# Separate dense-work schedules for the first and the last pass of the attention loop

A Trainium2 kernel in raw Bass, reviewed for correctness before it was run.

## The reference

~~~python
import numpy as np
import jax
import jax.numpy as jnp
def _softmax(x, axis=-1):
    return jax.nn.softmax(x, axis=axis)
def _gelu(x):
    return jax.nn.gelu(x, approximate=True)
def _silu(x):
    return jax.nn.silu(x)
def _sigmoid(x):
    return jax.nn.sigmoid(x)
def _layernorm(x, axis=-1, eps=1e-05):
    m = jnp.mean(x, axis=axis, keepdims=True)
    v = jnp.var(x, axis=axis, keepdims=True)
    return (x - m) / jnp.sqrt(v + eps)
def _scatter_add(tgt, idx, src, axis=0):
    return tgt.at[idx].add(src)
def _segment_sum(src, seg, n):
    return jax.ops.segment_sum(src, seg, n)
kernel_name = 'mk_vit_tower_cls_d1_tok_img768_r4_731d1c'
def setup_inputs(seed: int=0):
    np.random.seed(seed)
    _w = jnp.asarray
    def _rec_inputs():
        import jax
        import jax.numpy as jnp
        _rk = jax.random.key(seed)
        x = 7.57192e-06 + 1.00007 * jax.random.normal(jax.random.fold_in(_rk, 1), (32, 64, 64, 3), jnp.float32)
        cls_tok = 0.02 * jax.random.normal(jax.random.fold_in(_rk, 5), (1, 1, 192), jnp.float32)
        return (x, cls_tok)
    x, cls_tok = _rec_inputs()
    def _L0_tok_setup():
        import jax, jax.numpy as jnp
        import numpy as np
        PATCH_SIZES = (8, 16, 32)
        PROJ_DIM = 192
        C = 3
        def _extract_patches(images, p):
            B, H, W, Cc = images.shape
            nh, nw = (H // p, W // p)
            x = images.reshape(B, nh, p, nw, p, Cc)
            x = x.transpose(0, 1, 3, 2, 4, 5)
            return x.reshape(B, nh * nw, p * p * Cc)
        key = jax.random.key(seed)
        ks = jax.random.split(key, 1 + 2 * len(PATCH_SIZES))
        images = jax.random.normal(ks[0], (64, 224, 224, C), dtype=jnp.float32)
        inp = {'images': images}
        for i, p in enumerate(PATCH_SIZES):
            k_in = p * p * C
            scale = 1.0 / np.sqrt(k_in)
            inp[f'W{i}'] = jax.random.uniform(ks[1 + 2 * i], (k_in, PROJ_DIM), dtype=jnp.float32, minval=-scale, maxval=scale)
            inp[f'b{i}'] = jnp.zeros((PROJ_DIM,), dtype=jnp.float32)
        return inp
    _L0_tok_all = _L0_tok_setup()
    _L0_tok_in = {k: v for k, v in _L0_tok_all.items() if k in ('W0', 'b0', 'W1', 'b1', 'W2', 'b2')}
    del _L0_tok_all
    def _L0_attn_setup():
        import jax, jax.numpy as jnp
        import numpy as np
        B, T, D = (2, 512, 192)
        H, K, V = (8, 64, 96)
        F = 32
        def positional_features(positions, feature_size, seq_length):
            nb = feature_size // 2
            pow_rate = np.exp(np.log(seq_length + 1) / nb).astype(np.float32)
            center_widths = pow_rate ** jnp.arange(1, nb + 1, dtype=jnp.float32) - 1.0
            emb = (center_widths[None, :] > jnp.abs(positions)[:, None]).astype(jnp.float32)
            return jnp.concatenate([emb, jnp.sign(positions)[:, None] * emb], axis=-1)
        def relative_shift(x):
            b, h, t1, t2 = x.shape
            x = jnp.pad(x, ((0, 0), (0, 0), (0, 0), (1, 0)))
            x = x.reshape(b, h, t2 + 1, t1)[:, :, 1:, :].reshape(b, h, t1, t2)
            return x[..., :(t2 + 1) // 2]
        key = jax.random.key(seed)
        ks = jax.random.split(key, 9)
        w = lambda k, shape: jax.random.normal(k, shape, jnp.float32) * 0.02
        return {'x': jax.random.normal(ks[0], (B, T, D), jnp.float32), 'Wq': w(ks[1], (D, H * K)), 'Wk': w(ks[2], (D, H * K)), 'Wv': w(ks[3], (D, H * V)), 'Wrk': w(ks[4], (F, H * K)), 'r_w_bias': w(ks[5], (H, K)), 'r_r_bias': w(ks[6], (H, K)), 'Wo': w(ks[7], (H * V, D)), 'bo': jnp.zeros((D,), jnp.float32)}
    _L0_attn_all = _L0_attn_setup()
    _L0_attn_in = {k: v for k, v in _L0_attn_all.items() if k in ('Wq', 'Wk', 'Wv', 'Wrk', 'r_w_bias', 'r_r_bias', 'Wo', 'bo')}
    del _L0_attn_all
    def _L0_ffn_setup():
        import jax, jax.numpy as jnp
        import numpy as np
        B, S, D_IN, D_HID, D_OUT = (32, 128, 192, 768, 192)
        key = jax.random.key(seed)
        k1, k2, k3, k4 = jax.random.split(key, 4)
        init_k = float(np.sqrt(1.0 / D_IN))
        init_k2 = float(np.sqrt(1.0 / D_HID))
        x = jax.random.normal(k1, (B, S, D_IN), dtype=jnp.float32)
        in_weight = jax.random.uniform(k2, (D_HID, D_IN), dtype=jnp.float32, minval=-init_k, maxval=init_k)
        in_bias = jax.random.uniform(k3, (D_HID,), dtype=jnp.float32, minval=-init_k, maxval=init_k)
        out_weight = jax.random.uniform(k4, (D_HID, D_OUT), dtype=jnp.float32, minval=-init_k2, maxval=init_k2)
        return {'x': x, 'in_weight': in_weight, 'in_bias': in_bias, 'out_weight': out_weight}
    _L0_ffn_all = _L0_ffn_setup()
    _L0_ffn_in = {k: v for k, v in _L0_ffn_all.items() if k in ('in_weight', 'in_bias', 'out_weight')}
    del _L0_ffn_all
    return {'x': x, 'cls_tok': cls_tok, 'L0_tok_W0': _L0_tok_in['W0'], 'L0_tok_b0': _L0_tok_in['b0'], 'L0_tok_W1': _L0_tok_in['W1'], 'L0_tok_b1': _L0_tok_in['b1'], 'L0_tok_W2': _L0_tok_in['W2'], 'L0_tok_b2': _L0_tok_in['b2'], 'L0_attn_Wq': _L0_attn_in['Wq'], 'L0_attn_Wk': _L0_attn_in['Wk'], 'L0_attn_Wv': _L0_attn_in['Wv'], 'L0_attn_Wrk': _L0_attn_in['Wrk'], 'L0_attn_r_w_bias': _L0_attn_in['r_w_bias'], 'L0_attn_r_r_bias': _L0_attn_in['r_r_bias'], 'L0_attn_Wo': _L0_attn_in['Wo'], 'L0_attn_bo': _L0_attn_in['bo'], 'L0_ffn_in_weight': _L0_ffn_in['in_weight'], 'L0_ffn_in_bias': _L0_ffn_in['in_bias'], 'L0_ffn_out_weight': _L0_ffn_in['out_weight']}
def reference(x, cls_tok, L0_tok_W0, L0_tok_b0, L0_tok_W1, L0_tok_b1, L0_tok_W2, L0_tok_b2, L0_attn_Wq, L0_attn_Wk, L0_attn_Wv, L0_attn_Wrk, L0_attn_r_w_bias, L0_attn_r_r_bias, L0_attn_Wo, L0_attn_bo, L0_ffn_in_weight, L0_ffn_in_bias, L0_ffn_out_weight):
    import jax
    import jax.numpy as jnp
    def _L0_tok_ref(images, W0, b0, W1, b1, W2, b2):
        import jax, jax.numpy as jnp
        import numpy as np
        PATCH_SIZES = (8, 16, 32)
        PROJ_DIM = 192
        C = 3
        def _extract_patches(images, p):
            B, H, W, Cc = images.shape
            nh, nw = (H // p, W // p)
            x = images.reshape(B, nh, p, nw, p, Cc)
            x = x.transpose(0, 1, 3, 2, 4, 5)
            return x.reshape(B, nh * nw, p * p * Cc)
        Ws = (W0, W1, W2)
        bs = (b0, b1, b2)
        outs = []
        for p, W, b in zip(PATCH_SIZES, Ws, bs):
            patches = _extract_patches(images, p)
            outs.append(jnp.einsum('bnk,kd->bnd', patches, W) + b)
        return jnp.concatenate(outs, axis=1)
    def _L0_attn_ref(x, Wq, Wk, Wv, Wrk, r_w_bias, r_r_bias, Wo, bo):
        import jax, jax.numpy as jnp
        import numpy as np
        B, T, D = (2, 512, 192)
        H, K, V = (8, 64, 96)
        F = 32
        def positional_features(positions, feature_size, seq_length):
            nb = feature_size // 2
            pow_rate = np.exp(np.log(seq_length + 1) / nb).astype(np.float32)
            center_widths = pow_rate ** jnp.arange(1, nb + 1, dtype=jnp.float32) - 1.0
            emb = (center_widths[None, :] > jnp.abs(positions)[:, None]).astype(jnp.float32)
            return jnp.concatenate([emb, jnp.sign(positions)[:, None] * emb], axis=-1)
        def relative_shift(x):
            b, h, t1, t2 = x.shape
            x = jnp.pad(x, ((0, 0), (0, 0), (0, 0), (1, 0)))
            x = x.reshape(b, h, t2 + 1, t1)[:, :, 1:, :].reshape(b, h, t1, t2)
            return x[..., :(t2 + 1) // 2]
        b, t, _ = x.shape
        q = (x @ Wq).reshape(b, t, H, K).transpose(0, 2, 1, 3) * K ** (-0.5)
        k = (x @ Wk).reshape(b, t, H, K).transpose(0, 2, 1, 3)
        v = (x @ Wv).reshape(b, t, H, V).transpose(0, 2, 1, 3)
        content = jnp.einsum('bhtk,bhsk->bhts', q + r_w_bias[None, :, None, :], k)
        positions = jnp.arange(-t + 1, t, dtype=jnp.float32)
        pos_emb = positional_features(positions, F, t)
        r_k = (pos_emb @ Wrk).reshape(2 * t - 1, H, K)
        rel = jnp.einsum('bhtk,rhk->bhtr', q + r_r_bias[None, :, None, :], r_k)
        rel = relative_shift(rel)
        attn = jax.nn.softmax(content + rel, axis=-1)
        out = jnp.einsum('bhts,bhsv->bhtv', attn, v)
        out = out.transpose(0, 2, 1, 3).reshape(b, t, H * V)
        return out @ Wo + bo
    def _L0_ffn_ref(x, in_weight, in_bias, out_weight):
        import jax, jax.numpy as jnp
        import numpy as np
        B, S, D_IN, D_HID, D_OUT = (32, 128, 192, 768, 192)
        lead = x.shape[:-1]
        xt = x.reshape(-1, in_weight.shape[1])
        h = jax.nn.gelu(jnp.einsum('td,hd->th', xt, in_weight) + in_bias, approximate=False)
        out = jnp.einsum('th,ho->to', h, out_weight)
        return out.reshape(*lead, out_weight.shape[1])
    h = _L0_tok_ref(x, L0_tok_W0, L0_tok_b0, L0_tok_W1, L0_tok_b1, L0_tok_W2, L0_tok_b2)
    h = jnp.concatenate([jnp.broadcast_to(cls_tok, (h.shape[0], 1, h.shape[2])), h], axis=1)
    h = h + _L0_attn_ref(_layernorm(h, axis=-1), L0_attn_Wq, L0_attn_Wk, L0_attn_Wv, L0_attn_Wrk, L0_attn_r_w_bias, L0_attn_r_r_bias, L0_attn_Wo, L0_attn_bo)
    h = h + _L0_ffn_ref(_layernorm(h, axis=-1), L0_ffn_in_weight, L0_ffn_in_bias, L0_ffn_out_weight)
    return h
_drawn_inputs = setup_inputs
def setup_inputs(seed=0):
    import zlib
    import numpy as np
    out = dict(_drawn_inputs(seed))
    spreads = {'L0_tok_b0': (0.0, 0.1),
     'L0_tok_b1': (0.0, 0.1),
     'L0_tok_b2': (0.0, 0.1),
     'L0_attn_bo': (0.0, 0.1)}
    factors = {'cls_tok': 6.264,
     'L0_attn_Wq': 8.0,
     'L0_attn_Wk': 8.0,
     'L0_attn_Wrk': 8.0,
     'L0_attn_r_w_bias': 8.0,
     'L0_attn_r_r_bias': 8.0}
    for name, (base, spread) in spreads.items():
        noise = np.random.default_rng([zlib.crc32(name.encode()), seed]).standard_normal(out[name].shape)
        drawn = base * np.exp(spread * noise) if base else spread * noise
        out[name] = jnp.asarray(drawn.astype(out[name].dtype))
    for name, factor in factors.items():
        out[name] = (out[name] * factor).astype(out[name].dtype)
    return out
~~~

## The kernel before

This version passed the check below.

Parts that the change does not touch are left out, as marked.

~~~python
from contextlib import ExitStack
import numpy as np
import concourse.bass as bass
from concourse import mybir
F32 = mybir.dt.float32
F32R = mybir.dt.float32r
ALU = mybir.AluOpType
ACT = mybir.ActivationFunctionType
AX = mybir.AxisListType
B, IMG, CH = 32, 64, 3
D = 192
H, KD, VD, RF = 8, 64, 96, 32
OC = H * VD // 128
HID = 768
PATCHES = (8, 16, 32)
GRIDS = tuple(IMG // p for p in PATCHES)
FIRST_TOKEN = (1, 1 + GRIDS[0] ** 2, 1 + GRIDS[0] ** 2 + GRIDS[1] ** 2)
T = FIRST_TOKEN[2] + GRIDS[2] ** 2
EPS = 1e-5
QSCALE = KD ** -0.5
KC = 2
DK = D // KC
G = 4
NQ = B // G
NT = G * T
TILE = 114
TILES = [(j * TILE, min(TILE, NT - j * TILE)) for j in range(-(-NT // TILE))]
V_MOVES = [(j, slice(a - t0, b - t0), i, slice(a - i * T, b - i * T)) for j, (t0, rows) in enumerate(TILES)
           for i in range(G) for a, b in [(max(t0, i * T), min(t0 + rows, (i + 1) * T))] if a < b]
HH = H // 2
HALVES = 2 * G
HT = HH * T
J = 4
RG = -(-T // J)
RWIN = 2 * T - 1
OQ = OC // 2 * 4
RBATCH = 4
RBATCHES = -(-RG // RBATCH)
HB = H * G
QM = H * KD // 128
MH = HID // 128
PIX = PATCHES[0] ** 2 * CH
SUB = (PATCHES[2] // PATCHES[0]) ** 2
NB = B * GRIDS[2] ** 2
FINE = GRIDS[0] ** 2
TOK_TILES = ([("fine", i) for i in range(10, 16)] + [("mid", t) for t in range(4)] + [("large", 0)]
             + [("fine", i) for i in range(10)])
TOK_SIZE = {"fine": 0, "mid": 1, "large": 2}
LATE = 5 * G
REST = TOK_TILES.index(("fine", 2))
FIRST_MID, LARGE = TOK_TILES.index(("mid", 0)), TOK_TILES.index(("large", 0))
KA, KB = 128, D - 128
WQ, WK, WV, WIN = 0, H * KD, 2 * H * KD, 2 * H * KD + H * VD
WCOLS = WIN + HID
WIDE_GROUPS = ((WQ, WV), (WV, WIN), (WIN, WCOLS))
RING = 4
PRE_ORDER = ([("xt", k) for k in range(KC)] + [("qk", m) for m in range(4)] + [("qk", 4), ("u", 0), ("qk", 5), ("u", 1)]
             + [("rel", r) for r in range(RBATCHES)] + [("qk", m) for m in range(6, 2 * QM)]
             + [("v", n) for n in range(2 * len(TILES))])
PRE_N = {use: n for n, use in enumerate(PRE_ORDER)}
PRE_USES = len(PRE_ORDER)
POST_WO, POST_XT, POST_UP, POST_DOWN = 0, 3, 5, 5 + MH
POST_USES = POST_DOWN + 3
LAG_SUMS, LAG_PROBS, LAG_VALUES = 1, 2, 3
GELU_SLOT = 6
PLAN = {
    (0, 0): [("v", 0), ("norm1", 0)],
    (0, 1): [("v", 1)],
    (0, 2): [("norm1", 1)],
    (1, 0): [("v", 2)],
    (1, 2): [("xt", 0)],
    (2, 0): [("qk", 0), ("qk", 1)],
    (2, 1): [("qk", 2), ("qk", 3)],
    (2, 2): [("qk", 4), ("u", 0)],
    (3, 0): [("qk", 5)],
    (3, 1): [("u", 1), ("wo", 0)],
    (4, 0): [("wo", 1)],
    (4, 1): [("rel", 0), ("rel", 1)],
    (4, 2): [("wo", 2), ("norm2", 0)],
    (5, 0): [("rel", 2), ("rel", 3), ("norm2", 1)],
    (5, 1): [("rel", 4), ("rel", 5), ("bias", 0)],
    (5, 2): [("x2t", 0)],
    (6, 0): [("qk", 6)],
    (6, 1): [("up", 0), ("up", 1)],
    (6, 2): [("up", 2), ("up", 3)],
    (7, 0): [("up", 4), ("up", 5), ("qk", 7)],
    (7, 1): [("down", 0), ("down", 1)],
    (7, 2): [("down", 2)],
}
TAIL_WO = {0: 0, 2: 1}
OF_POST = ("wo", "norm2", "x2t", "up", "down")
assert PRE_N["qk", QM - 1] % 2 == PRE_N["u", 0] % 2 == PRE_N["u", 1] % 2 != PRE_N["rel", 0] % 2
assert PRE_USES % 2 == 0 and POST_USES % 2 == 0
def positional_windows():
    nb = RF // 2
    rate = np.exp(np.log(T + 1) / nb).astype(np.float32)
    widths = rate ** np.arange(1, nb + 1, dtype=np.float32) - np.float32(1)
    pos = np.arange(RWIN)[None, :] - np.arange(J)[:, None] - (T - 1)
    inside = (widths[None, :, None] > np.abs(pos)[:, None, :]).astype(np.float32)
    signed = np.sign(pos)[:, None, :] * inside
    return np.concatenate([inside, signed], axis=1).reshape(J * RF, RWIN).astype(np.float32)
def build(nc, ins, out):
    with ExitStack() as ctx:
        def sb(name, shape, dtype=F32):
            return ctx.enter_context(nc.sbuf_tensor(name, shape, dtype))
        def psum(name):
            return ctx.enter_context(nc.psum_tensor(name, [128, 512], F32))
        def sem(name):
            return ctx.enter_context(nc.semaphore(name))
        b_tok = sb("b_tok", [128, 3, D])
        w_hi = sb("w_hi", [128, WCOLS], F32R)
        w_lo = sb("w_lo", [128, WCOLS], F32R)
        w_bhi = sb("w_bhi", [128, WCOLS], F32R)
        w_blo = sb("w_blo", [128, WCOLS], F32R)
        w_rkt = sb("w_rkt", [128, HH, RF])
        rw_bias = sb("rw_bias", [128, QM])
        rr_bias = sb("rr_bias", [128, QM])
        r_diff = sb("r_diff", [128, QM])
        w_o = sb("w_o", [128, OC, D])
        b_o = sb("b_o", [128, D])
        b_in = sb("b_in", [128, MH])
        w_out = sb("w_out", [128, MH, D])
        ident = sb("ident", [128, 128])
        windows = sb("windows", [J * RF, RWIN])
        u_bias = sb("u_bias", [J * RF, H])
        zeros_bf = sb("zeros_bf", [128, 128], mybir.dt.bfloat16)
        neg_half = sb("neg_half", [128, 3])
        eps = sb("eps", [128, 3])
        spare = sb("spare", [1, 2])
        arena_v = sb("arena_v", [128, 2 * G * H * VD])
        v_sb = arena_v[:, :].rearrange("p (r i h v) -> p r i h v", r=2, i=G, h=H)
        w_tok2 = arena_v[0:DK, 0:KC * SUB * D].rearrange("p (k s d) -> p k s d", k=KC, s=SUB)
        arena_r = sb("arena_r", [128, 2 * HB * T])
        rel_sb = arena_r[:, :].rearrange("p (r n t) -> p r n t", r=2, n=HB)
        pix = arena_r[0:DK, 0:KC * SUB * NB].rearrange("p (k s n) -> p k s n", k=KC, s=SUB)
        k_sb = sb("k_sb", [128, 2, QM, NT])
        arena_k = k_sb[:, :, :, :].rearrange("p r m n -> p (r m n)")
        w_tok0 = arena_k[0:DK, 0:KC * D].rearrange("p (k d) -> p k d", k=KC)
        w_tok1 = arena_k[0:DK, KC * D:5 * KC * D].rearrange("p (k s d) -> p k s d", k=KC, s=4)
        arena_p = sb("arena_p", [128, max(3 * RING * HT, len(TOK_TILES) * D)])
        tok_sb = arena_p[:, 0:len(TOK_TILES) * D].rearrange("p (r d) -> p r d", r=len(TOK_TILES))
        hid = sb("hid", [128, MH, NT])
        pix_rest = hid[0:DK, :, :].rearrange("p m n -> p (m n)")[:, 0:KC * (B - LATE) * FINE].rearrange(
# ... lines 144 to 183 left out
        h_dram = nc.dram_tensor("h_scratch", (B, T, D), F32, kind="Internal").ap()
        h_rows = h_dram.rearrange("b t d -> (b t) d")
        out_rows = out.rearrange("b t d -> (b t) d")
        ld = {n: sem("ld_" + n) for n in (
            "w0", "fine", "late", "pix", "w1", "w2", "btok", "qk", "v", "u", "rwb", "o", "in", "bin", "out", "const")}
        tok_mm = sem("tok_mm")
        tok_add = sem("tok_add")
        fine_wr = sem("fine_wr")
        coarse_wr = sem("coarse_wr")
        first_wr = sem("first_wr")
        cls_wr = sem("cls_wr")
        cleared = sem("cleared")
        w_hi_done = sem("w_hi_done")
        w_split = sem("w_split")
        diff_done = sem("diff_done")
        x_hi_done = sem("x_hi_done")
        x2_hi_done = sem("x2_hi_done")
        u_mm = sem("u_mm")
        u_ready = sem("u_ready")
        h_ld = [sem("h_ld0"), sem("h_ld1")]
        hbo_done = sem("hbo_done")
        ln1_step = sem("ln1_step")
        ln2_step = sem("ln2_step")
        ln1_rstd_step = sem("ln1_rstd_step")
        ln2_rstd_step = sem("ln2_rstd_step")
        pre_full = [sem("pre_full0"), sem("pre_full1")]
        pre_evac = [sem("pre_evac0"), sem("pre_evac1")]
        post_full = [sem("post_full0"), sem("post_full1")]
        post_evac = [sem("post_evac0"), sem("post_evac1")]
        st_full = [sem("st_full0"), sem("st_full1")]
        st_evac = [sem("st_evac0"), sem("st_evac1")]
        s_full = [sem("s_full0"), sem("s_full1")]
        s_evac = [sem("s_evac0"), sem("s_evac1")]
        max_done = sem("max_done")
        exp_done = sem("exp_done")
        sum_done = sem("sum_done")
        recip_done = sem("recip_done")
        probn_done = sem("probn_done")
        pt_full, pt_evac = sem("pt_full"), sem("pt_evac")
        ot_full, ot_evac = sem("ot_full"), sem("ot_evac")
        v_moved = sem("v_moved")
        y_out = sem("y_out")
        block = ctx.enter_context(nc.Block())
        def wait(eng, s, value):
            if isinstance(value, int) and value <= 0:
                return
            eng.wait_ge(s, value)
        def pre_count(q, n):
            return q * (PRE_USES // 2) + (n // 2 + 1)
        def post_count(q, n):
            return q * (POST_USES // 2) + (n // 2 + 1)
        def lagged(q, par, slot, lag):
            if slot >= lag:
                return None if isinstance(q, int) and q == NQ else (q, par, slot - lag, q * HALVES + (slot - lag))
            if isinstance(q, int) and q == 0:
                return None
            k = slot - lag + HALVES
            return (q - 1, 1 - par, k, q * HALVES + (slot - lag))
        def image(where):
            q, _, k, _ = where
            return q * G + k // 2, k % 2
        def ring(where):
            return where[2] % RING
        def dense(work, q, par, slot, part, pre, post):
            for kind, n in PLAN.get((slot, part), ()):
                if kind not in work:
                    continue
                if kind == "v":
                    work[kind](q, par, n)
                elif kind in OF_POST and post:
                    work[kind](q - 1, 1 - par, n)
                elif kind not in OF_POST and pre:
                    work[kind](q + 1, 1 - par, n)
        def rel_copies(par, r):
            bank = pre_ps[PRE_N["rel", r] % 2]
            first = r * RBATCH
            whole = min(RBATCH, T // J - first)
            pairs = [(rel_sb[0:T, par, :, J * first:J * (first + whole)].rearrange("p n (g j) -> p n g j", j=J),
                      bank[0:T, 0:whole * J * HB].rearrange("p (g j n) -> p n g j", g=whole, j=J))]
            if first + whole < min(first + RBATCH, RG):
                js = T - J * (first + whole)
                pairs.append((rel_sb[0:T, par, :, J * (first + whole):T],
                              bank[0:T, whole * J * HB:(whole * J + js) * HB].rearrange("p (j n) -> p n j", j=js)))
            return pairs
        def passes(eng, iteration, tail):
            iteration(0, 0, pre=True, post=False)
            with eng.Fori(1, NQ - 1, 2) as q:
                iteration(q, 1, pre=True, post=True)
                iteration(q + 1, 0, pre=True, post=True)
            iteration(NQ - 1, 1, pre=False, post=True)
            tail(NQ, 0)
        @block.sync
        def _(sp):
            def load_weights(name, c0, c1):
                sp.dma_start(w_a_raw[:, c0:c1], ins["w_a"][:, c0:c1]).then_inc(ld[name], 16)
                sp.dma_start(w_b_raw[:, c0:c1], ins["w_b"][:, c0:c1]).then_inc(ld[name], 16)
            sp.dma_start(w_tok0, ins["w0"]).then_inc(ld["w0"], 16)
            sp.dma_start(pix_rest, ins["pix_fine"][:, :, LATE * FINE:]).then_inc(ld["fine"], 16)
            sp.dma_start(b_tok[:, :, :], ins["b_tok"]).then_inc(ld["btok"], 16)
            sp.dma_start(w_tok1, ins["w1"]).then_inc(ld["w1"], 16)
            for k in range(KC):
                sp.dma_start(pix[:, k], ins["pix"][:, k]).then_inc(ld["pix"], 16)
            sp.dma_start(pix_late, ins["pix_fine"][:, :, 0:LATE * FINE]).then_inc(ld["late"], 16)
            for k in range(KC):
                sp.dma_start(w_tok2[:, k], ins["w2"][:, k]).then_inc(ld["w2"], 16)
            sp.dma_start(w_rkt[:, :, :], ins["w_rkt"]).then_inc(ld["u"], 16)
            sp.dma_start(rr_bias[:, :], ins["rr_bias"]).then_inc(ld["u"], 16)
            sp.dma_start(rw_bias[:, :], ins["rw_bias"]).then_inc(ld["rwb"], 16)
            sp.dma_start(ident[:, :], ins["ident"]).then_inc(ld["const"], 16)
            sp.dma_start(windows[:, :], ins["windows"]).then_inc(ld["const"], 16)
            sp.dma_start(b_o[:, :], ins["b_o"]).then_inc(ld["const"], 16)
            load_weights("qk", WQ, WV)
            load_weights("v", WV, WIN)
            sp.dma_start(w_o[:, :, :], ins["w_o"]).then_inc(ld["o"], 16)
            load_weights("in", WIN, WCOLS)
            sp.dma_start(b_in[:, :], ins["b_in"]).then_inc(ld["bin"], 16)
            sp.dma_start(w_out[:, :, :], ins["w_out"]).then_inc(ld["out"], 16)
            def load_quad(q, par):
                wait(sp, ln1_step, (q - 1) * 9)
                wait(sp, hbo_done, q - 1)
                for j, (t0, rows) in enumerate(TILES):
                    sp.dma_start(h_in[0:rows, par, j, :],
                                 h_rows[bass.ds(q * NT + t0, rows), :]).then_inc(h_ld[par], 16)
            def move_values(q, par):
                wait(sp, ot_full, (q - 1) * HALVES + 1)
                for move, (j, rows, img, tokens) in enumerate(V_MOVES):
                    if move == 0 or V_MOVES[move - 1][0] < j:
# ... lines 311 to 349 left out
        def _(pool):
# ... lines 351 to 357 left out
            def split(group):
                c0, c1 = WIDE_GROUPS[group]
                for part, (raw, hi, lo) in enumerate(((w_a_raw, w_hi, w_lo), (w_b_raw, w_bhi, w_blo))):
                    pool.wait_ge(w_hi_done, 2 * group + part + 1)
                    nc.gpsimd.tensor_tensor(lo[:, c0:c1], raw[:, c0:c1], hi[:, c0:c1].bitcast(F32),
                                            ALU.subtract).then_inc(w_split, 1)
            def bias(q, par, _):
                pool.wait_ge(h_ld[par], (q - par) * 24 + 48)
                wait(pool, post_evac[0], post_count(q - 2, POST_WO + 2))
# ... lines 367 to 384 left out
            work = {
                "norm1": lambda q, par, part: part or rstd(q, ln1_step, ln1_rstd_step, ln1_mv, ln1_rstd),
                "norm2": lambda q, par, part: part or rstd(q, ln2_step, ln2_rstd_step, ln2_mv, ln2_rstd),
                "bias": bias,
            }
            def iteration(q, par, pre, post):
                for slot in range(HALVES):
                    dense(work, q, par, slot, 0, pre, post)
                    dense(work, q, par, slot, 1, pre, post)
                    normalize(lagged(q, par, slot, LAG_SUMS))
                    dense(work, q, par, slot, 2, pre, post)
            def tail(q, par):
                for slot in range(LAG_SUMS):
                    normalize(lagged(q, par, slot, LAG_SUMS))
                work["norm2"](q - 1, 1 - par, 0)
            split(0)
            split(1)
            work["norm1"](0, 0, 0)
            pool.wait_ge(tok_mm, len(TOK_TILES))
            nc.gpsimd.memset(u_diag[:, :, :, :, :], 0.0).then_inc(cleared, 1)
            pool.wait_ge(ld["const"], 48)
            bias(0, 0, 0)
            split(2)
            passes(pool, iteration, tail)
        @block.tensor
        def _(pe):
            def bias_products():
# ... lines 412 to 420 left out
                last.then_inc(u_mm, 1)
            for i, (kind, t) in enumerate(TOK_TILES):
                if i == 0:
                    pe.wait_ge(ld["w0"], 16)
# ... lines 425 to 428 left out
                if i == LARGE:
                    bias_products()
                    pe.wait_ge(ld["w2"], 32)
                if kind == "fine":
                    if i == LARGE + 1:
                        pe.wait_ge(ld["late"], 16)
                    source, c = (pix_late, 2 * t * FINE) if 2 * t < LATE else (pix_rest, (2 * t - LATE) * FINE)
                    products = [(source[:, k, c:c + 128], w_tok0[:, k, :]) for k in range(KC)]
                elif kind == "mid":
                    yb, xb = divmod(t, 2)
                    products = [(pix[:, k, (2 * yb + ya) * 4 + 2 * xb + xa, :], w_tok1[:, k, 2 * ya + xa, :])
                                for ya in range(2) for xa in range(2) for k in range(KC)]
                else:
                    products = [(pix[:, k, s, :], w_tok2[:, k, s, :]) for k in range(KC) for s in range(SUB)]
                wait(pe, tok_add, i - len(tok_ps) + 1)
# ... lines 444 to 447 left out
            def pre_use(q, n):
                wait(pe, pre_evac[n % 2], q * (PRE_USES // 2) + n // 2)
                return pre_ps[n % 2]
            def xt(q, par, _):
                pe.wait_ge(ln1_step, (q + 1) * 9)
                banks = [pre_use(q, PRE_N["xt", k]) for k in range(KC)]
                for k, (row, rows) in enumerate(((0, KA), (KA, KB))):
                    bank = banks[k]
                    for j, (t0, tokens) in enumerate(TILES):
                        last = nc.tensor.transpose(bank[0:rows, t0:t0 + tokens], xn[0:tokens, j, row:row + rows],
                                                   ident[0:tokens, 0:tokens])
                    last.then_inc(pre_full[PRE_N["xt", k] % 2], 1)
            def qk(q, par, m):
                n = PRE_N["qk", m]
                c = WQ + m * 128
                bank = pre_use(q, n)
                if m == 0:
                    for k in range(KC):
                        pe.wait_ge(pre_evac[PRE_N["xt", k] % 2], pre_count(q, PRE_N["xt", k]))
                passes_of = [(w_hi, x_hi), (w_hi, x_lo), (w_lo, x_hi), (w_bhi, x_b), (w_blo, x_b)]
                for i, (w, x) in enumerate(passes_of):
# ... lines 469 to 483 left out
            def u(q, par, half):
                n = PRE_N["u", half]
                bank = pre_use(q, n)
                m = QM - 2
                pe.wait_ge(pre_evac[PRE_N["qk", m] % 2], pre_count(q, PRE_N["qk", m]))
                nc.tensor.ldweights(zeros_bf[:, :], tile_position=(0, 0))
                p = KD * half
# ... lines 491 to 497 left out
                last.then_inc(pre_full[n % 2], 1)
            def rel(q, par, r):
                n = PRE_N["rel", r]
                bank = pre_use(q, n)
                if r == 0:
# ... lines 503 to 510 left out
            def content(where):
# ... lines 512 to 515 left out
                if k == 0:
                    for m in (2 * QM - 2, 2 * QM - 1):
                        pe.wait_ge(pre_evac[PRE_N["qk", m] % 2], pre_count(q, PRE_N["qk", m]))
                for half in range(2):
                    wait(pe, s_evac[half], n)
# ... lines 521 to 562 left out
            def post_use(q, n):
                if n >= 2:
                    wait(pe, post_evac[n % 2], q * (POST_USES // 2) + n // 2)
                return post_ps[n % 2]
            def wo(q, par, j):
                t0, rows = TILES[j]
                n = POST_WO + j
# ... lines 570 to 575 left out
                last.then_inc(post_full[n % 2], 1)
            def x2t(q, par, _):
                pe.wait_ge(ln2_step, (q + 1) * 9)
                banks = [post_use(q, POST_XT + k) for k in range(KC)]
                for k, (row, rows) in enumerate(((0, KA), (KA, KB))):
# ... lines 581 to 585 left out
                    last.then_inc(post_full[n % 2], 1)
            def up(q, par, m):
                n = POST_UP + m
                c = WIN + m * 128
# ... lines 590 to 598 left out
                last.then_inc(post_full[n % 2], 1)
            def down(q, par, j):
                t0, rows = TILES[j]
                n = POST_DOWN + j
# ... lines 603 to 609 left out
                last.then_inc(post_full[n % 2], 1)
            work = {"xt": xt, "qk": qk, "v": v, "u": u, "rel": rel, "wo": wo, "x2t": x2t, "up": up, "down": down}
            def iteration(q, par, pre, post):
                for slot in range(HALVES):
                    content(lagged(q, par, slot, 0))
                    dense(work, q, par, slot, 0, pre, post)
                    scores_transpose(lagged(q, par, slot, 0))
                    dense(work, q, par, slot, 1, pre, post)
                    probs_transpose(lagged(q, par, slot, LAG_PROBS))
                    dense(work, q, par, slot, 2, pre, post)
                    weighted_values(lagged(q, par, slot, LAG_VALUES))
            def tail(q, par):
                for slot in range(LAG_VALUES):
                    if slot < LAG_PROBS:
                        probs_transpose(lagged(q, par, slot, LAG_PROBS))
                    if slot in TAIL_WO:
                        wo(q - 1, 1 - par, TAIL_WO[slot])
                    weighted_values(lagged(q, par, slot, LAG_VALUES))
                wo(q - 1, 1 - par, 2)
                x2t(q - 1, 1 - par, 0)
                for m in range(MH):
                    up(q - 1, 1 - par, m)
                for j in range(3):
                    down(q - 1, 1 - par, j)
            pe.wait_ge(ld["const"], 48)
            pe.wait_ge(cleared, 2)
            xt(0, 0, 0)
            pe.wait_ge(w_split, 2)
            pe.wait_ge(u_ready, 1)
            for kind, n in PRE_ORDER[KC:]:
                if kind != "v":
                    work[kind](0, 0, n)
            pe.wait_ge(w_split, 4)
            for name, count in (("o", 16), ("out", 16)):
# ... lines 644 to 646 left out
        def _(act):
            def xt(q, par, _):
                for k, (rows, dst) in enumerate(((KA, x_hi), (KB, x_b))):
                    n = PRE_N["xt", k]
                    act.wait_ge(pre_full[n % 2], pre_count(q, n))
                    nc.scalar.copy(dst[0:rows, :], pre_ps[n % 2][0:rows, 0:NT]).then_inc(x_hi_done, 1)
            def qk(q, par, m):
                if m >= QM:
                    return
                n = PRE_N["qk", m]
                act.wait_ge(pre_full[n % 2], pre_count(q, n))
                nc.scalar.activation(q_sb[:, par, m, :], pre_ps[n % 2][:, 0:NT], ACT.Identity,
                                     bias=rw_bias[:, m:m + 1], scale=QSCALE).then_inc(pre_evac[n % 2], 1)
            def v(q, par, j):
                rows = TILES[j][1]
                if j == 0:
                    wait(act, v_moved, q * 16 * len(V_MOVES))
                for half in range(2):
                    n = PRE_N["v", 2 * j + half]
                    act.wait_ge(pre_full[n % 2], pre_count(q, n))
                    nc.scalar.copy(v_tiles[0:rows, j, half * HH * VD:(half + 1) * HH * VD],
                                   pre_ps[n % 2][0:rows, 0:HH * VD]).then_inc(pre_evac[n % 2], 1)
            def rel(q, par, r):
                if r % 2:
                    return
                n = PRE_N["rel", r]
                act.wait_ge(pre_full[n % 2], pre_count(q, n))
                for o, i in rel_copies(par, r):
# ... lines 675 to 691 left out
            def outputs_copy(where):
# ... lines 693 to 698 left out
                nc.scalar.copy(ot_sb[:, half * c:(half + 1) * c, img * T:(img + 1) * T],
                               ot_ps[:, 0:c * T].rearrange("p (c t) -> p c t", c=c)).then_inc(ot_evac, 1)
            def x2t(q, par, _):
                for k, (rows, dst) in enumerate(((KA, x2_hi), (KB, x2_b))):
                    n = POST_XT + k
                    act.wait_ge(post_full[n % 2], post_count(q, n))
                    nc.scalar.copy(dst[0:rows, :], post_ps[n % 2][0:rows, 0:NT]).then_inc(x2_hi_done, 1)
            def up(q, par, m):
                n = POST_UP + m
                act.wait_ge(post_full[n % 2], post_count(q, n))
                nc.scalar.activation(hid[:, m, :], post_ps[n % 2][:, 0:NT], ACT.Gelu,
                                     bias=b_in[:, m:m + 1]).then_inc(post_evac[n % 2], 1)
            work = {"xt": xt, "qk": qk, "v": v, "rel": rel, "x2t": x2t, "up": up}
            def iteration(q, par, pre, post):
                for slot in range(HALVES):
                    dense(work, q, par, slot, 0, pre, post)
                    dense(work, q, par, slot, 1, pre, post)
                    if slot == GELU_SLOT + 1:
                        exponentials(lagged(q, par, slot - 1, 0))
                    probs_copy(lagged(q, par, slot, LAG_PROBS))
                    dense(work, q, par, slot, 2, pre, post)
                    if slot != GELU_SLOT:
                        exponentials(lagged(q, par, slot, 0))
                    outputs_copy(lagged(q, par, slot, LAG_VALUES))
            def tail(q, par):
                for slot in range(LAG_VALUES):
                    if slot < LAG_PROBS:
                        probs_copy(lagged(q, par, slot, LAG_PROBS))
                    outputs_copy(lagged(q, par, slot, LAG_VALUES))
                x2t(q - 1, 1 - par, 0)
                for m in range(MH):
                    up(q - 1, 1 - par, m)
            for i, (kind, t) in enumerate(TOK_TILES):
                if i == LARGE:
                    for name, (c0, c1) in zip(("qk", "v", "in"), WIDE_GROUPS):
                        act.wait_ge(ld[name], 32)
                        nc.scalar.copy(w_hi[:, c0:c1], w_a_raw[:, c0:c1]).then_inc(w_hi_done, 1)
# ... lines 736 to 738 left out
                act.wait_ge(tok_add, i + 1)
                size = TOK_SIZE[kind]
                rows = h_dram[:, FIRST_TOKEN[size]:FIRST_TOKEN[size] + GRIDS[size] ** 2, :]
                if kind == "fine":
                    act.dma_start(rows[2 * t:2 * t + 2], tok_sb[:, i, :]).then_inc(
                        first_wr if 2 * t < G else fine_wr, 16)
                elif kind == "mid":
                    rows = rows.rearrange("b (Y y X x) d -> y x Y X b d", Y=2, X=2, y=2)[t // 2, t % 2]
                    for Y in range(2):
                        act.dma_start(rows[Y], tok_sb[64 * Y:64 * Y + 64, i, :]).then_inc(coarse_wr, 16)
                else:
                    act.dma_start(rows.rearrange("b n d -> n b d"), tok_sb[:, i, :]).then_inc(coarse_wr, 16)
            xt(0, 0, 0)
            act.wait_ge(ld["rwb"], 16)
            for kind, n in PRE_ORDER[KC:]:
                if kind in ("qk", "rel"):
                    work[kind](0, 0, n)
            act.wait_ge(ld["bin"], 16)
            act.wait_ge(coarse_wr, 9 * 16)
# ... lines 758 to 761 left out
        def _(dve):
            dve.wait_ge(ld["btok"], 16)
            def add_bias(i):
                dve.wait_ge(tok_mm, i + 1)
                kind = TOK_TILES[i][0]
                nc.vector.tensor_tensor(tok_sb[:, i, :], tok_ps[i % len(tok_ps)][:, 0:D],
                                        b_tok[:, TOK_SIZE[kind], :], ALU.add).then_inc(tok_add, 1)
            def aggregate(q, step, stats, mv):
                dve.wait_ge(step, q * 9 + 3)
# ... lines 771 to 773 left out
            def normalize(q, step, rstd_step, src, mv, rstd, dst):
                dve.wait_ge(rstd_step, 2 * (q + 1))
                for j, (_, rows) in enumerate(TILES):
                    nc.vector.tensor_scalar(dst[0:rows, j, :], src[0:rows, j, :], mv[0:rows, j, 0:1],
                                            rstd[0:rows, j:j + 1], ALU.subtract, ALU.mult).then_inc(step, 1)
            def norm1(q, par, part):
                if part == 0:
                    dve.wait_ge(h_ld[par], (q - par) * 24 + 48)
                    for j, (_, rows) in enumerate(TILES):
                        nc.vector.bn_stats(ln1_stats[0:rows, j, :], h_in[0:rows, par, j, :]).then_inc(ln1_step, 1)
                    aggregate(q, ln1_step, ln1_stats, ln1_mv)
                else:
                    normalize(q, ln1_step, ln1_rstd_step, h_in[:, par], ln1_mv, ln1_rstd, xn)
            def xt(q, par, _):
                for k, (src, dst) in enumerate(((x_hi, x_lo[:, :]), (x_b, x_b[KB:2 * KB, :]))):
                    n = PRE_N["xt", k]
                    rows = (KA, KB)[k]
                    dve.wait_ge(x_hi_done, 2 * q + (k + 1))
                    nc.vector.tensor_tensor(dst, pre_ps[n % 2][0:rows, 0:NT], src[0:rows, :].bitcast(F32),
                                            ALU.subtract).then_inc(pre_evac[n % 2], 1)
            def qk(q, par, m):
                if m < QM:
                    return
                n = PRE_N["qk", m]
                dve.wait_ge(pre_full[n % 2], pre_count(q, n))
                nc.vector.tensor_copy(k_sb[:, par, m - QM, :], pre_ps[n % 2][:, 0:NT]).then_inc(pre_evac[n % 2], 1)
            def u(q, par, half):
# ... lines 801 to 810 left out
                last.then_inc(pre_evac[n % 2], 1)
            def rel(q, par, r):
                if r % 2 == 0:
                    return
                n = PRE_N["rel", r]
                dve.wait_ge(pre_full[n % 2], pre_count(q, n))
                for o, i in rel_copies(par, r):
                    last = nc.vector.tensor_copy(o, i)
                last.then_inc(pre_evac[n % 2], 1)
            def scores_add(where):
# ... lines 821 to 824 left out
                if k == 0:
                    for r in (RBATCHES - 2, RBATCHES - 1):
                        dve.wait_ge(pre_evac[PRE_N["rel", r] % 2], pre_count(q, PRE_N["rel", r]))
                for half in range(2):
                    dve.wait_ge(st_full[half], n + 1)
                    rel = rel_sb[0:T, par].rearrange("p (h i) t -> p h i t", i=G)[:, half::2, img, :]
                    nc.vector.tensor_tensor(st_sb[:, half], s_ps[half][0:T, 0:HT].rearrange("p (h t) -> p h t", h=HH),
                                            rel, ALU.add).then_inc(st_evac[half], 1)
            def scores_shift(where):
                if where is None:
# ... lines 835 to 842 left out
            def prob_sums(where):
# ... lines 844 to 849 left out
                nc.vector.reciprocal(precip[:, buf], psums[:, buf]).then_inc(recip_done, 1)
            def wo(q, par, j):
                rows = TILES[j][1]
                n = POST_WO + j
# ... lines 854 to 859 left out
                nc.vector.bn_stats(ln2_stats[0:rows, j, :], h1[0:rows, j, :]).then_inc(ln2_step, 1)
            def norm2(q, par, part):
                if part == 0:
                    aggregate(q, ln2_step, ln2_stats, ln2_mv)
                else:
                    normalize(q, ln2_step, ln2_rstd_step, h1, ln2_mv, ln2_rstd, x2)
            def x2t(q, par, _):
                for k, (src, dst) in enumerate(((x2_hi, x2_lo[:, :]), (x2_b, x2_b[KB:2 * KB, :]))):
                    n = POST_XT + k
                    rows = (KA, KB)[k]
                    dve.wait_ge(x2_hi_done, 2 * q + (k + 1))
                    nc.vector.tensor_tensor(dst, post_ps[n % 2][0:rows, 0:NT], src[0:rows, :].bitcast(F32),
                                            ALU.subtract).then_inc(post_evac[n % 2], 1)
            def down(q, par, j):
                rows = TILES[j][1]
                n = POST_DOWN + j
# ... lines 876 to 878 left out
                nc.vector.tensor_tensor(y_sb[0:rows, j, :], post_ps[n % 2][0:rows, 0:D], h1[0:rows, j, :],
                                        ALU.add).then_inc(post_evac[n % 2], 1)
            work = {"norm1": norm1, "xt": xt, "qk": qk, "u": u, "rel": rel, "wo": wo, "norm2": norm2,
                    "x2t": x2t, "down": down}
            def iteration(q, par, pre, post):
                for slot in range(HALVES):
                    scores_add(lagged(q, par, slot, 0))
                    dense(work, q, par, slot, 0, pre, post)
                    scores_shift(lagged(q, par, slot, 0))
                    dense(work, q, par, slot, 1, pre, post)
                    prob_sums(lagged(q, par, slot, LAG_SUMS))
                    dense(work, q, par, slot, 2, pre, post)
            def tail(q, par):
                for slot in range(LAG_SUMS):
                    prob_sums(lagged(q, par, slot, LAG_SUMS))
                for j in range(3):
                    wo(q - 1, 1 - par, j)
                norm2(q - 1, 1 - par, 0)
                norm2(q - 1, 1 - par, 1)
                x2t(q - 1, 1 - par, 0)
                for j in range(3):
                    down(q - 1, 1 - par, j)
            for i in range(len(TOK_TILES)):
                if i == FIRST_MID:
# ... lines 903 to 912 left out
            dve.wait_ge(cleared, 1)
            norm1(0, 0, 0)
            norm1(0, 0, 1)
            xt(0, 0, 0)
            dve.wait_ge(cleared, 3)
            for kind, n in PRE_ORDER[KC:]:
                if kind != "v":
                    work[kind](0, 0, n)
            passes(dve, iteration, tail)
def kernel(x, cls_tok, L0_tok_W0, L0_tok_b0, L0_tok_W1, L0_tok_b1, L0_tok_W2, L0_tok_b2, L0_attn_Wq, L0_attn_Wk,
# ... lines 923 to 959 left out
    for name, value in arrays.items():
        value = np.ascontiguousarray(value)
        feeds[f"in_{name}"] = value
        ins[name] = nc.dram_tensor(f"in_{name}", value.shape, mybir.dt.from_np(value.dtype), kind="ExternalInput").ap()
    out = nc.dram_tensor("out_h", (B, T, D), F32, kind="ExternalOutput").ap()
# ... lines 965 to 968 left out
~~~

## The change

The pass loop interleaves attention on one group of four images with projections for the next group and the output and FFN work of the previous group. The first pass has no previous group and the last has no next group, so running the shared `PLAN` with entries filtered out leaves their dense work bunched. The change gives these passes their own tables, `PLAN_FIRST` and `PLAN_LAST`, which spread the remaining work more evenly over the slots. `dense` picks the table from `pre` and `post`, and all engines read the same table.

~~~diff
--- before.py
+++ after.py
@@ -84,8 +84,42 @@
     (6, 1): [("up", 0), ("up", 1)],
     (6, 2): [("up", 2), ("up", 3)],
     (7, 0): [("up", 4), ("up", 5), ("qk", 7)],
     (7, 1): [("down", 0), ("down", 1)],
+    (7, 2): [("down", 2)],
+}
+PLAN_FIRST = {
+    (0, 0): [("v", 0), ("norm1", 0)],
+    (0, 1): [("v", 1)],
+    (0, 2): [("norm1", 1)],
+    (1, 0): [("v", 2)],
+    (1, 2): [("xt", 0)],
+    (2, 0): [("qk", 0), ("qk", 1)],
+    (2, 1): [("qk", 2), ("qk", 3)],
+    (2, 2): [("qk", 4)],
+    (3, 0): [("u", 0)],
+    (3, 1): [("qk", 5)],
+    (3, 2): [("u", 1)],
+    (4, 0): [("rel", 0)],
+    (5, 0): [("rel", 1), ("bias", 0)],
+    (6, 0): [("rel", 2)],
+    (6, 2): [("qk", 6)],
+    (7, 0): [("qk", 7)],
+}
+PLAN_LAST = {
+    (0, 0): [("v", 0)],
+    (0, 1): [("v", 1)],
+    (1, 0): [("v", 2)],
+    (2, 0): [("wo", 0)],
+    (4, 0): [("wo", 1)],
+    (4, 2): [("wo", 2), ("norm2", 0)],
+    (5, 0): [("norm2", 1)],
+    (5, 2): [("x2t", 0)],
+    (6, 0): [("up", 0), ("up", 1)],
+    (6, 1): [("up", 2), ("up", 3)],
+    (6, 2): [("up", 4), ("up", 5)],
+    (7, 0): [("down", 0)],
+    (7, 1): [("down", 1)],
     (7, 2): [("down", 2)],
 }
 TAIL_WO = {0: 0, 2: 1}
 OF_POST = ("wo", "norm2", "x2t", "up", "down")
@@ -244,16 +278,17 @@
             return q * G + k // 2, k % 2
         def ring(where):
             return where[2] % RING
         def dense(work, q, par, slot, part, pre, post):
-            for kind, n in PLAN.get((slot, part), ()):
+            plan = PLAN if pre and post else PLAN_FIRST if pre else PLAN_LAST
+            for kind, n in plan.get((slot, part), ()):
                 if kind not in work:
                     continue
                 if kind == "v":
                     work[kind](q, par, n)
-                elif kind in OF_POST and post:
+                elif kind in OF_POST:
                     work[kind](q - 1, 1 - par, n)
-                elif kind not in OF_POST and pre:
+                else:
                     work[kind](q + 1, 1 - par, n)
         def rel_copies(par, r):
             bank = pre_ps[PRE_N["rel", r] % 2]
             first = r * RBATCH
~~~

## The check

The check is the build for the chip, then a run in the instruction-level simulator with its race detector on. The run must end, and the outputs must be finite and agree with the reference within bounds. The ways it can end:

A. it passes
B. a data race: two accesses to the same memory (SBUF, PSUM or DRAM) that nothing orders, a PSUM bank conflict among them
C. a semaphore race: a wait that different increments can meet, or an increment or clear that is not ordered with a wait and can change what the wait sees
D. deadlock or hang: instructions wait on each other for ever, whether the build finds the cycle, the simulator stops, or the run times out
E. NaN or inf turns up in an output or on the way
F. wrong values: finite, but they differ from the reference by more than the check allows
G. a read of memory that was never written or still holds another tile's data, or an access out of bounds
H. the build refuses the kernel: no space, an operand or instruction that the hardware rules do not allow, or a check of the builder such as low-precision accumulation
I. the chip stops the program with an error

## The review, before the run

**What must hold.** The bank counters are absolute. `pre_use` waits for `q * (PRE_USES // 2) + n // 2`, and `pre_count` is `q * (PRE_USES // 2) + (n // 2 + 1)`. The prologue and the tables are therefore valid only if together they issue, for each quad, every use in `PRE_ORDER`, in that order on each bank. An omitted use can never be made up, because every later wait on that bank counts it.

**Sizes.** `T` = 81 + 4 = 85, `G` = 4, `NT` = 340 with three tiles, `QM` = 4 and `MH` = 6. `RG` = ceil(85/4) = 22, so `RBATCHES` = ceil(22/4) = 6. `RBATCH` of 4 fills a bank exactly: 4 * `J` * `HB` = 4 * 4 * 32 = 512. `PRE_ORDER` numbers its uses as follows:
- xt 0–1, qk0–3 2–5
- qk4 6, u0 7, qk5 8, u1 9
- rel0–5 10–15
- qk6 16, qk7 17, v 18–23

`PRE_USES` is 24, which is 12 per bank for each quad.

**`PLAN_FIRST`, the least trustworthy place.** It lists v 0–2, norm1 0–1, xt, qk 0–7, u 0–1 and bias. For rel it has only `(4, 0): [("rel", 0)]`, `(5, 0): [("rel", 1), ("bias", 0)]` and `(6, 0): [("rel", 2)]`. `PLAN` issues rel 0 to 5. Batches 3, 4 and 5 of quad 1 appear nowhere else: the prologue issues quad 0 only, and the loop pass `q = 1` prepares quad 2.

Bank 0 during `iteration(0, 0, pre=True, post=False)`:
- Quad 0 gives 12 evacuations, the last three (n = 18, 20, 22) from the v entries of slots 0 and 1.
- Quad 1 gives n = 0, 2, 4, 6, 8, 10 and 12, which is 7. The total is 19.
- At `(6, 2)` PE runs `qk(1, 1, 6)` with n = 16. `pre_use(1, 16)` waits for `pre_evac[0]` >= 12 + 8 = 20.

The missing increment belongs to rel 4 (n = 14). No engine has it in its remaining program ahead of this wait. PE stops there. DVE reaches the same entry and waits for `pre_full[0]` >= 12 + 9 = 21, which needs PE. ACT and Pool then stall on later scores and sums. Bank 1 has the same defect: qk 7 (n = 17) needs 20, while n = 1, 3, 5, 7, 9 and 11 give only 18.

**Does anything fail earlier?**
- The uses before slot 6 keep `PRE_ORDER`. rel 1 (n = 11) needs 12 + 5 on bank 1 and gets it. rel 2 (n = 12) needs 18 on bank 0 and has 12 + 6.
- PE, ACT and DVE read one table, so producer and evacuator agree up to the stall.
- `bias` moves from part 1 to part 0 of slot 5. On Pool nothing stands between those parts. For q = 1 its `post_evac` target is negative, so that wait is skipped as before.
- xt stays at `(1, 2)`, behind the last v at `(1, 0)`, so the order of reuse of `x_hi`, `x_lo` and `x_b` is unchanged.
- The unwritten part of `rel_sb[:, 1]` would be read only in pass 1. `scores_add` there also waits for the evacuation of rel 4 and rel 5, so no unwritten read comes first.
- No tensor, shape or operand changes, so the build has nothing new to refuse.

**`PLAN_LAST`.** It holds v 0–2, wo 0–2, norm2 0–1, x2t, up 0–5 and down 0–2, which is complete and in POST order. wo 0 at `(2, 0)` needs only images 0 and 1 of the previous quad. wo 2 at `(4, 2)` follows the final lagged outputs of slot 2. This table is sound but is never reached.

**`dense`.** `PLAN if pre and post else PLAN_FIRST if pre else PLAN_LAST` matches the three call forms in `passes`. Dropping the `and post` / `and pre` guards is safe, since neither edge table contains the other kind.

**Numerics.** Nothing changes in the arithmetic.

Chances: A 2, B 1, C 1, D 93, E 0.5, F 1, G 1, H 0.5, I 0.

Forecast: D

## The result

The version deadlocked.

~~~text
DeadlockException: Deadlock detected!
simulate(): machine quiescent with 22 timeline(s) still parked — deadlock:
  core 0 I-1203: parked on DeviceAcquire { device: Engine { engine: PE, component: WAIT_STAGE }, role: OTHER, parts: DeviceParts { mask: 65535, mode: 0 } }
  core 0 I-1203: parked on SemWait { wait: SyncWait { sync_type: semaphore, id: 139, ant_name: Some("pre_evac0"), wait_mode: sem_ge_imm, wait_value: Some(20), wait_reg: None }, receive_overhead_ns: 29 }
  core 0 I-1204: parked on DeviceAcquire { device: Engine { engine: PE, component: WAIT_STAGE }, role: OTHER, parts: DeviceParts { mask: 65535, mode: 0 } }
  core 0 I-1205: parked on DeviceAcquire { device: Engine { engine: PE, component: WAIT_STAGE }, role: OTHER, parts: DeviceParts { mask: 65535, mode: 0 } }
  core 0 I-1206: parked on DeviceAcquire { device: Engine { engine: PE, component: WAIT_STAGE }, role: OTHER, parts: DeviceParts { mask: 65535, mode: 0 } }
  core 0 I-1207: parked on DeviceAcquire { device: Engine { engine: PE, component: WAIT_STAGE }, role: OTHER, parts: DeviceParts { mask: 65535, mode: 0 } }
  core 0 I-1209: parked on DeviceAcquire { device: Engine { engine: PE, component: WAIT_STAGE }, role: OTHER, parts: DeviceParts { mask: 65535, mode: 0 } }
  core 0 I-137: parked on SemWait { wait: SyncWait { sync_type: semaphore, id: 139, ant_name: Some("pre_evac0"), wait_mode: sem_ge_reg, wait_value: None, wait_reg: Some("SP_tmp_134") }, receive_overhead_ns: 0 }
  core 0 I-3071: parked on SemWait { wait: SyncWait { sync_type: semaphore, id: 160, ant_name: Some("ot_full"), wait_mode: sem_ge_imm, wait_value: Some(4), wait_reg: None }, receive_overhead_ns: 8 }
  core 0 I-3073: parked on DeviceAcquire { device: Engine { engine: Activation, component: WAIT_STAGE }, role: OTHER, parts: DeviceParts { mask: 65535, mode: 0 } }
  core 0 I-3780: parked on SemWait { wait: SyncWait { sync_type: semaphore, id: 137, ant_name: Some("pre_full0"), wait_mode: sem_ge_imm, wait_value: Some(21), wait_reg: None }, receive_overhead_ns: 7 }
  core 0 I-3782: parked on DeviceAcquire { device: Engine { engine: DVE, component: WAIT_STAGE }, role: OTHER, parts: DeviceParts { mask: 65535, mode: 0 } }
  core 0 I-3784: parked on DeviceAcquire { device: Engine { engine: DVE, component: WAIT_STAGE }, role: OTHER, parts: DeviceParts { mask: 65535, mode: 0 } }
  core 0 I-3786: parked on DeviceAcquire { device: Engine { engine: DVE, component: WAIT_STAGE }, role: OTHER, parts: DeviceParts { mask: 65535, mode: 0 } }
[cut]
~~~

## The repair

A later version passed the same check. Against the failing version:

~~~diff
--- before.py
+++ after.py
@@ -93,21 +93,21 @@
     (0, 2): [("norm1", 1)],
     (1, 0): [("v", 2)],
     (1, 2): [("xt", 0)],
     (2, 0): [("qk", 0), ("qk", 1)],
     (2, 1): [("qk", 2), ("qk", 3)],
     (2, 2): [("qk", 4)],
     (3, 0): [("u", 0)],
     (3, 1): [("qk", 5)],
     (3, 2): [("u", 1)],
-    (4, 0): [("rel", 0)],
-    (5, 0): [("rel", 1), ("bias", 0)],
-    (6, 0): [("rel", 2)],
+    (4, 0): [("rel", 0), ("rel", 1)],
+    (5, 0): [("rel", 2), ("rel", 3), ("bias", 0)],
+    (6, 0): [("rel", 4), ("rel", 5)],
     (6, 2): [("qk", 6)],
     (7, 0): [("qk", 7)],
 }
 PLAN_LAST = {
     (0, 0): [("v", 0)],
     (0, 1): [("v", 1)],
     (1, 0): [("v", 2)],
     (2, 0): [("wo", 0)],
     (4, 0): [("wo", 1)],
~~~

## Why

**The lines.** `PLAN_FIRST` is now the whole dense schedule of `iteration(0, 0, pre=True, post=False)`. Its only rel entries are `(4, 0): [("rel", 0)]`, `(5, 0): [("rel", 1), ("bias", 0)]` and `(6, 0): [("rel", 2)]`. With `RBATCHES` = 6, `PRE_ORDER` has rel 0 to 5 at uses n = 10 to 15. Rel 3, 4 and 5 of quad 1 are issued nowhere: the prologue works on quad 0, and the loop's first trip, q = 1, prepares quads 2 and 3.

**Why an omitted use blocks.** `pre_use` waits for `q * (PRE_USES // 2) + n // 2`. This target comes from the use's position in `PRE_ORDER`, not from the work actually issued.

On `pre_evac[0]` during the first pass:
- Quad 0 gives 12: nine from the prologue (n = 0 to 16, even) and three from its v uses in slots 0 and 1 (n = 18, 20, 22).
- Quad 1 gives 7: n = 0, 2, 4, 6, 8, 10, 12.
- The total is 19. At `(6, 2)`, PE's `qk(1, 1, 6)` has n = 16 and needs 12 + 8 = 20.

The missing increment is ACT's evacuation of rel 4 (n = 14). PE's parked wait is on `pre_evac0` with immediate 20. The immediate fits a pass outside the register-driven loop.

**Who waits for whom, in code order.**
1. PE in slot 6 runs content, part 0, `scores_transpose`, part 1 and `probs_transpose`, then stops in part 2 at qk 6. Its `weighted_values` for half 3 (slot 6, lag 3) stands after that.
2. DVE reaches the same entry and waits for `pre_full0` at `pre_count(1, 16)` = 12 + 9 = 21. PE has filled that bank 19 times.
3. ACT skips qk 6, since `m >= QM`, and skips the exponentials, since slot 6 is `GELU_SLOT`. It then calls `outputs_copy` for half 3, which fits the wait on `ot_full` at 4. PE would supply that after its own wait.

ACT's next evacuation of bank 0 is a v use of quad 1 in the next pass, which also needs PE. So nothing can raise `pre_evac0` to 20.

Bank 1 has the same defect. Without rel 3 and rel 5 it reaches 18, and qk 7 needs 20. The run stopped before that wait.

**The repair.** It puts rel 0 and 1 at `(4, 0)`, rel 2 and 3 at `(5, 0)` and rel 4 and 5 at `(6, 0)`, in `PRE_ORDER`. Bank 0 then has n = 0 to 14, eight evacuations, and reaches 20 before qk 6. Bank 1 reaches 20 before qk 7. `pre_full0` gets its twentieth fill from rel 4 and its twenty-first from qk 6.

This cures the fault. Batches 3 to 5 fill columns 48 to 84 of `rel_sb[:, 1]`, which `scores_add` reads for quad 1. Lowering the wait targets alone would have left those logits missing (not run).

By the counts, the added rel 3, 4 and 5 remove the deadlock, and moving rel 1 and rel 2 one entry earlier only packs the schedule. `bias` stays in its slot, and `PLAN_LAST` and `dense` are unchanged and passed.

**Not settled.** The wait list is cut, so Pool's place is not shown. I-137 waits on `pre_evac0` through an SP register, in lines that are left out. Restoring the three batches without moving rel 1 and rel 2 was not run.

## On a chip

Yes: only 19 of the increments in the instruction streams can happen before the wait for 20 is met, so a chip would hang there too, as the code's counts show. The Trainium skill's page "Debugging Trainium Hangs" names an unsatisfiable set of semaphore waits as a usual cause of kernel hangs, and the execute would be expected to end in a timeout (not run).

## The review in hindsight

The review was right. The deciding step was to number every use in `PRE_ORDER` and compare the list with `PLAN_FIRST`, which exposed rel 3 to 5 as absent. It then put numbers on the first starved wait: "`pre_use(1, 16)` waits for `pre_evac[0]` >= 12 + 8 = 20". The tool printed that 20, and also the 21 the review gave for DVE on `pre_full0`.

One detail was loose: "ACT and Pool then stall on later scores and sums". The message shows a wait on `ot_full` at 4. In ACT's `iteration`, slot 6 skips the exponentials (`if slot != GELU_SLOT`) and goes to `outputs_copy(lagged(q, par, slot, LAG_VALUES))`. ACT therefore stalls on the value product of half 3, before it reaches any later scores. The forecast does not depend on this.

The review also cleared `PLAN_LAST` and the simplified branch in `dense`. Both passed unchanged in the repaired version.

## What to carry to other kernels

When one schedule table is split into several, check each new table as a complete list against the order that numbers the uses. Here the semaphore targets came from position in `PRE_ORDER`, so one dropped entry left every later wait on that bank short. All engines reading the same table shows only that they agree with each other, not that the work is complete. Count the increments at the first wait after the sparse part of the table; a shortfall of one is enough to stop the kernel.
